# Buffer depth of the value-projection tile in the hand-scheduled full-attention pipeline

A Trainium2 kernel in Tile, reviewed for correctness before it was run.

## The reference

~~~python
import numpy as np
import jax
import jax.numpy as jnp
def _softmax(x, axis=-1):
    return jax.nn.softmax(x, axis=axis)
def _gelu(x):
    return jax.nn.gelu(x, approximate=True)
def _silu(x):
    return jax.nn.silu(x)
def _sigmoid(x):
    return jax.nn.sigmoid(x)
def _layernorm(x, axis=-1, eps=1e-05):
    m = jnp.mean(x, axis=axis, keepdims=True)
    v = jnp.var(x, axis=axis, keepdims=True)
    return (x - m) / jnp.sqrt(v + eps)
def _scatter_add(tgt, idx, src, axis=0):
    return tgt.at[idx].add(src)
def _segment_sum(src, seg, n):
    return jax.ops.segment_sum(src, seg, n)
kernel_name = 'mk_hybrid_d1_jaxref_r8_c8e238'
def setup_inputs(seed: int=0):
    np.random.seed(seed)
    _w = jnp.asarray
    def _L0_attn_a_setup():
        import jax, jax.numpy as jnp
        import numpy as np
        BATCH, SEQ, D_MODEL, N_HEADS, D_HEAD = (2, 256, 256, 16, 128)
        ATTN_SCALE = np.sqrt(D_HEAD).astype(np.float32)
        IGNORE = jnp.float32(-100000.0)
        key = jax.random.key(seed)
        ks = jax.random.split(key, 5)
        init = 1.0 / np.sqrt(D_MODEL)
        return {'x': jax.random.normal(ks[0], (BATCH, SEQ, D_MODEL), jnp.float32), 'W_Q': jax.random.normal(ks[1], (N_HEADS, D_MODEL, D_HEAD), jnp.float32) * init, 'W_K': jax.random.normal(ks[2], (N_HEADS, D_MODEL, D_HEAD), jnp.float32) * init, 'W_V': jax.random.normal(ks[3], (N_HEADS, D_MODEL, D_HEAD), jnp.float32) * init, 'W_O': jax.random.normal(ks[4], (N_HEADS, D_HEAD, D_MODEL), jnp.float32) * init, 'b_Q': jnp.zeros((N_HEADS, D_HEAD), jnp.float32), 'b_K': jnp.zeros((N_HEADS, D_HEAD), jnp.float32), 'b_V': jnp.zeros((N_HEADS, D_HEAD), jnp.float32), 'b_O': jnp.zeros((D_MODEL,), jnp.float32)}
    _L0_attn_a_in = _L0_attn_a_setup()
    def _L0_attn_b_setup():
        import jax, jax.numpy as jnp
        import numpy as np
        EMBED = 256
        HEADS = 16
        NOPE = 128
        VDIM = 128
        ROPE = 64
        Q_HEAD = NOPE + ROPE
        KV_RANK = 64
        BASE = 10000.0
        def _rope(x, offset=0):
            d = x.shape[-1]
            n = x.shape[-2]
            theta = BASE ** (-2.0 * jnp.arange(d // 2, dtype=jnp.float32) / d)
            pos = jnp.arange(n, dtype=jnp.float32) + offset
            ang = pos[:, None] * theta[None, :]
            cos, sin = (jnp.cos(ang), jnp.sin(ang))
            x1 = x[..., 0::2]
            x2 = x[..., 1::2]
            o1 = x1 * cos - x2 * sin
            o2 = x1 * sin + x2 * cos
            return jnp.stack([o1, o2], axis=-1).reshape(x.shape)
        key = jax.random.key(seed)
        ks = jax.random.split(key, 6)
        b, n = (2, 256)
        s = lambda fin: 1.0 / np.sqrt(fin)
        return {'x': jax.random.normal(ks[0], (b, n, EMBED), jnp.float32), 'Wqa': jax.random.normal(ks[1], (EMBED, 64), jnp.float32) * s(EMBED), 'Wqb': jax.random.normal(ks[2], (64, HEADS * Q_HEAD), jnp.float32) * s(64), 'Wkva': jax.random.normal(ks[3], (EMBED, KV_RANK + ROPE), jnp.float32) * s(EMBED), 'Wkvb': jax.random.normal(ks[4], (KV_RANK, HEADS * (NOPE + VDIM)), jnp.float32) * s(KV_RANK), 'Wout': jax.random.normal(ks[5], (HEADS * VDIM, EMBED), jnp.float32) * s(HEADS * VDIM)}
    _L0_attn_b_in = _L0_attn_b_setup()
    def _L0_ffn_setup():
        import jax, jax.numpy as jnp
        import numpy as np
        L, B, D = (256, 1, 256)
        H = 16
        DK, DV = (D // 2, D)
        HDK, HDV = (DK // H, DV // H)
        RATIO = 2
        BASE = 10000.0
        EPS = 1e-05
        def _apply_rotary(x, cos, sin):
            d2 = x.shape[-1] // 2
            x1, x2 = (x[..., :d2], x[..., d2:])
            return jnp.concatenate([x1 * cos - x2 * sin, x2 * cos + x1 * sin], axis=-1)
        key = jax.random.key(seed)
        ks = jax.random.split(key, 8)
        s = 0.02
        return {'x': jax.random.normal(ks[0], (L, B, D), jnp.float32), 'conv_w': jax.random.normal(ks[1], (D, 2), jnp.float32) * 0.5, 'Wq': jax.random.normal(ks[2], (D, DK), jnp.float32) * s, 'Wk': jax.random.normal(ks[3], (D, DK), jnp.float32) * s, 'Wv': jax.random.normal(ks[4], (D, DV), jnp.float32) * s, 'Wg': jax.random.normal(ks[5], (D, DV), jnp.float32) * s, 'router_w': jax.random.normal(ks[6], (H, HDV, RATIO), jnp.float32) * s, 'Wout': jax.random.normal(ks[7], (DV, D), jnp.float32) * s}
    _L0_ffn_in = _L0_ffn_setup()
    _d = {'L0_attn_a_x': _L0_attn_a_in['x'], 'L0_attn_a_W_Q': _L0_attn_a_in['W_Q'], 'L0_attn_a_W_K': _L0_attn_a_in['W_K'], 'L0_attn_a_W_V': _L0_attn_a_in['W_V'], 'L0_attn_a_W_O': _L0_attn_a_in['W_O'], 'L0_attn_a_b_Q': _L0_attn_a_in['b_Q'], 'L0_attn_a_b_K': _L0_attn_a_in['b_K'], 'L0_attn_a_b_V': _L0_attn_a_in['b_V'], 'L0_attn_a_b_O': _L0_attn_a_in['b_O'], 'L0_attn_b_Wqa': _L0_attn_b_in['Wqa'], 'L0_attn_b_Wqb': _L0_attn_b_in['Wqb'], 'L0_attn_b_Wkva': _L0_attn_b_in['Wkva'], 'L0_attn_b_Wkvb': _L0_attn_b_in['Wkvb'], 'L0_attn_b_Wout': _L0_attn_b_in['Wout'], 'L0_ffn_conv_w': _L0_ffn_in['conv_w'], 'L0_ffn_Wq': _L0_ffn_in['Wq'], 'L0_ffn_Wk': _L0_ffn_in['Wk'], 'L0_ffn_Wv': _L0_ffn_in['Wv'], 'L0_ffn_Wg': _L0_ffn_in['Wg'], 'L0_ffn_router_w': _L0_ffn_in['router_w'], 'L0_ffn_Wout': _L0_ffn_in['Wout']}
    _x0 = _d['L0_attn_a_x']
    _d['L0_attn_a_x'] = jax.random.normal(jax.random.fold_in(jax.random.key(seed), 1), (4, 512, 256), dtype=_x0.dtype)
    del _x0
    return _d
def reference(L0_attn_a_x, L0_attn_a_W_Q, L0_attn_a_W_K, L0_attn_a_W_V, L0_attn_a_W_O, L0_attn_a_b_Q, L0_attn_a_b_K, L0_attn_a_b_V, L0_attn_a_b_O, L0_attn_b_Wqa, L0_attn_b_Wqb, L0_attn_b_Wkva, L0_attn_b_Wkvb, L0_attn_b_Wout, L0_ffn_conv_w, L0_ffn_Wq, L0_ffn_Wk, L0_ffn_Wv, L0_ffn_Wg, L0_ffn_router_w, L0_ffn_Wout):
    def _L0_attn_a_ref(x, W_Q, W_K, W_V, W_O, b_Q, b_K, b_V, b_O):
        import jax, jax.numpy as jnp
        import numpy as np
        BATCH, SEQ, D_MODEL, N_HEADS, D_HEAD = (2, 256, 256, 16, 128)
        ATTN_SCALE = np.sqrt(D_HEAD).astype(np.float32)
        IGNORE = jnp.float32(-100000.0)
        q = jnp.einsum('bpd,hde->bphe', x, W_Q) + b_Q
        k = jnp.einsum('bpd,hde->bphe', x, W_K) + b_K
        v = jnp.einsum('bpd,hde->bphe', x, W_V) + b_V
        scores = jnp.einsum('bqhe,bkhe->bhqk', q, k) / ATTN_SCALE
        S = x.shape[1]
        causal = jnp.tril(jnp.ones((S, S), bool))
        scores = jnp.where(causal, scores, IGNORE)
        attn = jax.nn.softmax(scores, axis=-1)
        z = jnp.einsum('bkhe,bhqk->bqhe', v, attn)
        out = jnp.einsum('bqhe,hed->bqd', z, W_O) + b_O
        return out
    def _L0_attn_b_ref(x, Wqa, Wqb, Wkva, Wkvb, Wout):
        import jax, jax.numpy as jnp
        import numpy as np
        EMBED = 256
        HEADS = 16
        NOPE = 128
        VDIM = 128
        ROPE = 64
        Q_HEAD = NOPE + ROPE
        KV_RANK = 64
        BASE = 10000.0
        def _rope(x, offset=0):
            d = x.shape[-1]
            n = x.shape[-2]
            theta = BASE ** (-2.0 * jnp.arange(d // 2, dtype=jnp.float32) / d)
            pos = jnp.arange(n, dtype=jnp.float32) + offset
            ang = pos[:, None] * theta[None, :]
            cos, sin = (jnp.cos(ang), jnp.sin(ang))
            x1 = x[..., 0::2]
            x2 = x[..., 1::2]
            o1 = x1 * cos - x2 * sin
            o2 = x1 * sin + x2 * cos
            return jnp.stack([o1, o2], axis=-1).reshape(x.shape)
        b, n, _ = x.shape
        q = x @ Wqa @ Wqb
        q = q.reshape(b, n, HEADS, Q_HEAD).transpose(0, 2, 1, 3)
        q_nope, q_pe = (q[..., :NOPE], q[..., NOPE:])
        ckv = x @ Wkva
        compressed, k_pe = (ckv[..., :KV_RANK], ckv[..., KV_RANK:])
        k_pe = jnp.broadcast_to(k_pe[:, None], (b, HEADS, n, ROPE))
        kv = compressed @ Wkvb
        kv = kv.reshape(b, n, HEADS, NOPE + VDIM).transpose(0, 2, 1, 3)
        k_nope, v = (kv[..., :NOPE], kv[..., NOPE:])
        q_pe = _rope(q_pe)
        k_pe = _rope(k_pe)
        qf = jnp.concatenate([q_nope, q_pe], axis=-1)
        kf = jnp.concatenate([k_nope, k_pe], axis=-1)
        scale = 1.0 / np.sqrt(Q_HEAD)
        scores = jnp.einsum('bhnd,bhmd->bhnm', qf, kf) * scale
        causal = jnp.tril(jnp.ones((n, n), dtype=bool))
        scores = jnp.where(causal, scores, jnp.finfo(scores.dtype).min)
        attn = jax.nn.softmax(scores, axis=-1)
        out = jnp.einsum('bhnm,bhmd->bhnd', attn, v)
        out = out.transpose(0, 2, 1, 3).reshape(b, n, HEADS * VDIM)
        return out @ Wout
    def _L0_ffn_ref(x, conv_w, Wq, Wk, Wv, Wg, router_w, Wout):
        import jax, jax.numpy as jnp
        import numpy as np
        L, B, D = (256, 1, 256)
        H = 16
        DK, DV = (D // 2, D)
        HDK, HDV = (DK // H, DV // H)
        RATIO = 2
        BASE = 10000.0
        EPS = 1e-05
        def _apply_rotary(x, cos, sin):
            d2 = x.shape[-1] // 2
            x1, x2 = (x[..., :d2], x[..., d2:])
            return jnp.concatenate([x1 * cos - x2 * sin, x2 * cos + x1 * sin], axis=-1)
        x = jnp.transpose(x, (1, 0, 2))
        b, l, d = x.shape
        x_prev = jnp.pad(x, ((0, 0), (1, 0), (0, 0)))[:, :l]
        x = jax.nn.silu(x_prev * conv_w[:, 0] + x * conv_w[:, 1])
        q = jax.nn.silu(x @ Wq)
        k = x @ Wk
        v = x @ Wv
        g = x @ Wg
        q = q.reshape(b, l, H, HDK).transpose(0, 2, 1, 3)
        k = k.reshape(b, l, H, HDK).transpose(0, 2, 1, 3)
        v = v.reshape(b, l, H, HDV).transpose(0, 2, 1, 3)
        inv_freq = 1.0 / BASE ** (jnp.arange(0, HDK, 2, dtype=jnp.float32) / HDK)
        freqs = jnp.arange(l, dtype=jnp.float32)[:, None] * inv_freq[None, :]
        cos, sin = (jnp.cos(freqs), jnp.sin(freqs))
        q = _apply_rotary(q, cos, sin)
        k = _apply_rotary(k, cos, sin)
        logits = jnp.einsum('bhld,hdr->bhlr', v, router_w)
        scores = jax.nn.softmax(logits, axis=-1)
        onehot = jax.nn.one_hot(jnp.argmax(scores, axis=-1), RATIO, dtype=scores.dtype)
        masked_scores = scores * onehot
        masked_ind = onehot
        sum_ind = jnp.cumsum(masked_ind, axis=2)
        norm = jnp.where(sum_ind > 0, 1.0 / jnp.maximum(sum_ind, 1.0), 0.0)[..., None]
        q_exp = q[:, :, :, None, :] * masked_scores[..., None] * norm
        k_exp = k[:, :, :, None, :] * masked_ind[..., None]
        q_exp = q_exp.reshape(b, H, l, RATIO * HDK)
        k_exp = k_exp.reshape(b, H, l, RATIO * HDK)
        qk = jnp.einsum('bhld,bhmd->bhlm', q_exp, k_exp) * HDK ** (-0.5)
        mask = jnp.tril(jnp.ones((l, l), dtype=qk.dtype))
        qk = qk * mask
        o = jnp.einsum('bhlm,bhmd->bhld', qk, v)
        o = o.transpose(0, 2, 1, 3)
        mu = jnp.mean(o, axis=-1, keepdims=True)
        var = jnp.var(o, axis=-1, keepdims=True)
        o = (o - mu) / jnp.sqrt(var + EPS)
        out = jax.nn.silu(g) * o.reshape(b, l, d)
        out = out @ Wout
        return jnp.transpose(out, (1, 0, 2))
    x = L0_attn_a_x
    x = x + _L0_attn_a_ref(_layernorm(x, axis=-1), L0_attn_a_W_Q, L0_attn_a_W_K, L0_attn_a_W_V, L0_attn_a_W_O, L0_attn_a_b_Q, L0_attn_a_b_K, L0_attn_a_b_V, L0_attn_a_b_O)
    x = x + _L0_ffn_ref(_layernorm(x, axis=-1), L0_ffn_conv_w, L0_ffn_Wq, L0_ffn_Wk, L0_ffn_Wv, L0_ffn_Wg, L0_ffn_router_w, L0_ffn_Wout)
    x = x + _L0_attn_b_ref(_layernorm(x, axis=-1), L0_attn_b_Wqa, L0_attn_b_Wqb, L0_attn_b_Wkva, L0_attn_b_Wkvb, L0_attn_b_Wout)
    x = x + _L0_ffn_ref(_layernorm(x, axis=-1), L0_ffn_conv_w, L0_ffn_Wq, L0_ffn_Wk, L0_ffn_Wv, L0_ffn_Wg, L0_ffn_router_w, L0_ffn_Wout)
    return x
_drawn_inputs = setup_inputs
def setup_inputs(seed=0):
    import zlib
    import numpy as np
    out = dict(_drawn_inputs(seed))
    spreads = {'L0_attn_a_b_Q': (0.0, 0.1),
     'L0_attn_a_b_K': (0.0, 0.8),
     'L0_attn_a_b_V': (0.0, 0.1),
     'L0_attn_a_b_O': (0.0, 0.1)}
    factors = {'L0_ffn_conv_w': 8.0,
     'L0_ffn_Wq': 8.0,
     'L0_ffn_Wk': 8.0,
     'L0_ffn_Wv': 8.0,
     'L0_ffn_Wg': 8.0,
     'L0_ffn_router_w': 8.0,
     'L0_ffn_Wout': 8.0}
    for name, (base, spread) in spreads.items():
        noise = np.random.default_rng([zlib.crc32(name.encode()), seed]).standard_normal(out[name].shape)
        drawn = base * np.exp(spread * noise) if base else spread * noise
        out[name] = jnp.asarray(drawn.astype(out[name].dtype))
    for name, factor in factors.items():
        out[name] = (out[name] * factor).astype(out[name].dtype)
    return out
~~~

## The kernel before

This version deadlocked:

~~~text
DeadlockException: Deadlock detected!
Tile v_564 (needed by I-568, InstTensorCopy from kernel.py::170) is waiting for a slot of tag 'v' (without tag= or offset=, a tile's tag is its name) of pool 'a' (bufs=2); all of that tag's slots are held by v_243, v_305.
Tile ps_sc_600 (needed by I-601, InstMatmult from kernel.py::200) is waiting for a slot of tag 'sc' of pool 'psum' (bufs=3); all of that tag's slots are held by ps_sc_579, ps_sc_583, ps_sc_587.
If the tiles on a line above must be live at the same time, raise bufs= for their tag or give some of them another tag.
  line 840, in kernel: with tile.TileContext(nc) as tc:
~~~

~~~python
import math
from contextlib import ExitStack
import numpy as np
import concourse.bass as bass
import concourse.tile as tile
from concourse import mybir
from concourse._compat import with_exitstack
from concourse.masks import make_causal_mask, make_identity
F32 = mybir.dt.float32
AF = mybir.ActivationFunctionType
ALU = mybir.AluOpType
AX = mybir.AxisListType
PSUM = bass.MemoryType.PSUM
P = 128
B, S, D = 4, 512, 256
NT = S // P
DC = D // P
H = 16
DH = 128
RANK = 64
NOPE, ROPE, VDIM = 128, 64, 128
QHEAD = NOPE + ROPE
HDK, HDV = 8, 16
DK, DV = 128, 256
NIN = 2 * DK + 2 * DV + H
EPS = 1e-5
MASK = -1e30
@with_exitstack
def network(ctx: ExitStack, tc: tile.TileContext, ins: dict, out: bass.AP):
    nc = tc.nc
    const = ctx.enter_context(tc.tile_pool(name="const", bufs=1))
    xpool = ctx.enter_context(tc.tile_pool(name="x", bufs=1))
    xtpool = ctx.enter_context(tc.tile_pool(name="xT", bufs=6))
    lnpool = ctx.enter_context(tc.tile_pool(name="ln", bufs=2))
    psum = ctx.enter_context(tc.tile_pool(name="psum", bufs=1, space=PSUM))
    def ps_sc():
        return psum.tile([P, 512], F32, tag="sc", name="ps_sc", bufs=3)
    def ps_tp():
        return psum.tile([P, 512], F32, tag="tp", name="ps_tp", bufs=2)
    def ps_mm():
        return psum.tile([P, 512], F32, tag="mm", name="ps_mm", bufs=3)
    turn = [0]
    def evict(dst, src):
        turn[0] ^= 1
        if turn[0]:
            nc.vector.tensor_copy(dst, src)
        else:
            nc.scalar.copy(dst, src)
    x = [
        [xpool.tile([P, D], F32, tag=f"x{b}_{t}", name=f"x{b}_{t}") for t in range(NT)]
        for b in range(B)
    ]
    def load_x(b):
        for t in range(NT):
            nc.sync.dma_start(x[b][t], ins["x"][b, t * P : (t + 1) * P, :])
    load_x(0)
    ident = const.tile([P, P], F32, name="ident")
    make_identity(nc, ident)
    causal = const.tile([P, P], F32, name="causal")
    make_causal_mask(nc, causal, MASK)
    eps = const.tile([P, 1], F32, name="eps")
    nc.gpsimd.memset(eps, EPS)
    def normalise(tiles):
        n = len(tiles)
        stats = lnpool.tile([P, n, 6], F32, name="stats")
        mv = lnpool.tile([P, n, 2], F32, name="mv")
        for i, xt in enumerate(tiles):
            nc.vector.bn_stats(stats[:, i, :], xt)
            nc.vector.bn_aggr(mv[:, i, :], stats[:, i, :])
        std = lnpool.tile([P, n], F32, name="std")
        nc.scalar.activation(std, mv[:, :, 1], AF.Sqrt, bias=eps, scale=1.0)
        rstd = lnpool.tile([P, n], F32, name="rstd")
        nc.vector.reciprocal(rstd, std)
        normed = []
        for i, xt in enumerate(tiles):
            xn = lnpool.tile([P, D], F32, name="xn", bufs=4)
            nc.vector.tensor_scalar(
                xn, xt, mv[:, i, 0:1], rstd[:, i : i + 1], ALU.subtract, ALU.mult
            )
            normed.append(xn)
        return normed
    def transpose_in(normed, places):
        for xn, place in zip(normed, places):
            pt = ps_tp()
            for c in range(DC):
                nc.tensor.transpose(pt[:, c * P : (c + 1) * P], xn[:, c * P : (c + 1) * P], ident)
            evict(place, pt[:, : DC * P].rearrange("p (c s) -> p c s", c=DC))
    def layernorm_T(tiles, places):
        transpose_in(normalise(tiles), places)
    def tiles_of(xT):
        return [xT[:, :, t * P : (t + 1) * P] for t in range(NT)]
    def new_xT():
        return xtpool.tile([P, DC, S], F32, tag="xT", name="xT")
    def xT_of_batch(b):
        xT = new_xT()
        layernorm_T(x[b], tiles_of(xT))
        return xT
    Q = 32
    NQ = P // Q
    NB = NT * (NT + 1) // 2
    first_block = [k * NT - k * (k - 1) // 2 for k in range(NT)]
    def turn_squares(pr, sq, k):
        f, n = first_block[k], NT - k
        nc.vector.transpose(
            sq[:, :, f : f + n, :].rearrange("p j t b -> p t j b"),
            pr[:, k:, k * P : (k + 1) * P].rearrange("p t (j b) -> p t j b", b=Q),
        )
    def carry_squares(pT, sq):
        for i in range(NQ):
            for j in range(NQ):
                nc.sync.dma_start(pT[j * Q : (j + 1) * Q, i], sq[i * Q : (i + 1) * Q, j])
    def attend_values(pT, values):
        pz = ps_mm()
        z = pz.rearrange("p (i t b) -> p i t b", i=NQ, t=NT)
        for k in range(NT):
            f, n = first_block[k], NT - k
            nc.tensor.matmul(
                z[:, :, k:, :],
                lhsT=values[k],
                rhs=pT[:, :, f : f + n, :],
                start=(k == 0),
                stop=(k == NT - 1),
            )
        return pz
    def attention_full():
        HG = 4
        with tc.tile_pool(name="aw", bufs=1) as wp, tc.tile_pool(name="a", bufs=2) as ap:
            wq = [wp.tile([P, DC, HG * DH], F32, name=f"wq{g}", tag=f"wq{g}") for g in range(H // HG)]
            wk = [wp.tile([P, DC, HG * DH], F32, name=f"wk{g}", tag=f"wk{g}") for g in range(H // HG)]
            wv = [wp.tile([P, DC, HG * DH], F32, name=f"wv{g}", tag=f"wv{g}") for g in range(H // HG)]
            bias = wp.tile([P, 3, H], F32, name="bias")
            bo = wp.tile([P, D], F32, name="bo")
            wo = wp.tile([P, H, D], F32, name="wo")
            nc.sync.dma_start(bias, ins["a_b"])
            for g in range(H // HG):
                for w, name in ((wq, "a_wq"), (wk, "a_wk"), (wv, "a_wv")):
                    nc.sync.dma_start(w[g], ins[name][:, :, g * HG * DH : (g + 1) * HG * DH])
                if g == 0:
                    nc.sync.dma_start(bo, ins["a_bo"].partition_broadcast(P))
                    for b in range(1, B):
                        load_x(b)
            nc.sync.dma_start(wo, ins["a_wo"])
            mask = wp.tile([P, S], F32, name="mask_a")
            nc.gpsimd.memset(mask[:, : S - P], 0.0)
            nc.vector.tensor_copy(mask[:, S - P :], causal)
            scale = 1.0 / math.sqrt(DH)
            bq = wp.tile([P, H], F32, name="bq")
            nc.vector.tensor_scalar(bq, bias[:, 0, :], scale, None, ALU.mult)
            xTs, normed = {}, {}
            def take_bias(b):
                for t in range(NT):
                    nc.gpsimd.tensor_tensor(x[b][t], x[b][t], bo, ALU.add)
            for b in range(2):
                xTs[b] = xT_of_batch(b)
                take_bias(b)
            values, queries, keys, probs, squares, turned, zTs = {}, {}, {}, {}, {}, {}, {}
            def project_values(u, t):
                b, h = units[u]
                if t == 0:
                    values[u] = ap.tile([P, NT, HG * DH], F32, tag="v", name="v")
                pv = ps_mm()
                for c in range(DC):
                    nc.tensor.matmul(
                        pv,
                        lhsT=xTs[b][:, c, t * P : (t + 1) * P],
                        rhs=wv[h // HG][:, c, :],
                        start=(c == 0),
                        stop=(c == DC - 1),
                    )
                nc.scalar.copy(values[u][:, t, :], pv)
            def project(u, w):
                b, h = units[u]
                g, j = divmod(h, HG)
                ps = ps_mm()
                for c in range(DC):
                    nc.tensor.matmul(
                        ps,
                        lhsT=w[g][:, c, j * DH : (j + 1) * DH],
                        rhs=xTs[b][:, c, :],
                        start=(c == 0),
                        stop=(c == DC - 1),
                    )
                if w is wq:
                    queries[u] = ap.tile([P, S], F32, tag="qT", name="qT", bufs=2)
                    nc.scalar.activation(
                        queries[u], ps, AF.Identity, bias=bq[:, h : h + 1], scale=scale
                    )
                else:
                    keys[u] = ap.tile([P, S], F32, tag="kT", name="kT", bufs=2)
                    nc.vector.tensor_scalar(keys[u], ps, bias[:, 1, h : h + 1], None, ALU.add)
            def score(u, t):
                if t == 0:
                    pr = ap.tile([P, NT, S], F32, tag="probs", name="probs", bufs=2)
                    nmax = ap.tile([P, NT], F32, tag="nmax", name="nmax", bufs=4)
                    total = ap.tile([P, NT], F32, tag="total", name="total", bufs=4)
                    probs[u] = pr, nmax, total
                pr, nmax, total = probs[u]
                n = (t + 1) * P
                ps = ps_sc()
                nc.tensor.matmul(
                    ps[:, :n],
                    lhsT=queries[u][:, t * P : (t + 1) * P],
                    rhs=keys[u][:, :n],
                    start=True,
                    stop=True,
                )
                nc.vector.tensor_tensor_reduce(
                    ps[:, :n], ps[:, :n], mask[:, S - n :], -1.0, 3.0e38, ALU.add, ALU.min, nmax[:, t : t + 1]
                )
                nc.scalar.activation(
                    pr[:, t, :n],
                    ps[:, :n],
                    AF.Exp,
                    bias=nmax[:, t : t + 1],
                    scale=-1.0,
                    accum_out=total[:, t : t + 1],
                )
            def divide(u):
                pr, _, total = probs[u]
                inv = ap.tile([P, NT], F32, tag="inv", name="inv", bufs=4)
                nc.vector.reciprocal(inv, total)
                for t in range(NT):
                    n = (t + 1) * P
                    nc.gpsimd.tensor_scalar(
                        pr[:, t, :n], pr[:, t, :n], inv[:, t : t + 1], 1.0, ALU.mult, ALU.mult
                    )
            def turn_one(u, k):
                if k == 0:
                    squares[u] = ap.tile([P, NQ, NB, Q], F32, tag="squares", name="squares", bufs=2)
                turn_squares(probs[u][0], squares[u], k)
            def carry(u):
                turned[u] = ap.tile([P, NQ, NB, Q], F32, tag="probsT", name="probsT", bufs=3)
                carry_squares(turned[u], squares.pop(u))
            def mix(u):
                b, h = units[u]
                j = h % HG
                v = values[u - j]
                pz = attend_values(turned.pop(u), [v[:, k, j * DH : (j + 1) * DH] for k in range(NT)])
                zTs[u] = ap.tile([P, NT, NQ, Q], F32, tag="zT", name="zT", bufs=9)
                nc.vector.tensor_scalar(
                    zTs[u].rearrange("p t i b -> p i t b"),
                    pz.rearrange("p (i t b) -> p i t b", i=NQ, t=NT),
                    bias[:, 2, h : h + 1],
                    None,
                    ALU.add,
                )
            def output(u, t):
                b, h = units[u]
                po = ps_mm()
                for i in range(HG):
                    nc.tensor.matmul(
                        po[:, :D],
                        lhsT=zTs[u + i][:, t].rearrange("p i b -> p (i b)"),
                        rhs=wo[:, h + i, :],
                        start=(i == 0),
                        stop=(i == HG - 1),
                    )
                nc.vector.tensor_tensor(x[b][t], x[b][t], po[:, :D], ALU.add)
            done = []
            units = [(b, h) for b in range(B) for h in range(H)]
            n = len(units)
            with tc.manual_schedule():
                for t in range(NT):
                    project_values(0, t)
                project(0, wq)
                project(0, wk)
                for i in range(n + HG + 4):
                    now = i < n
                    if now:
                        for t in range(3):
                            score(i, t)
                    if 0 < i <= n:
                        for k in range(3):
                            turn_one(i - 1, k)
                    if i + 1 < n:
                        project(i + 1, wq)
                    if now:
                        score(i, 3)
                    if 0 < i <= n:
                        turn_one(i - 1, 3)
                        carry(i - 1)
                    if i + 1 < n:
                        project(i + 1, wk)
                    if now:
                        divide(i)
                    if i // HG * HG + HG < n:
                        project_values(i // HG * HG + HG, i % HG)
                    if 1 < i < n + 2:
                        mix(i - 2)
                    first = (i - HG - 2) // HG * HG
                    if 0 <= first < n:
                        output(first, (i - HG - 2) % HG)
                    b, h = divmod(i, H)
                    if b + 2 < B and h in (8, 9):
                        if h == 8:
                            normed[b + 2] = normalise(x[b + 2])
                            take_bias(b + 2)
                        else:
                            xTs[b + 2] = new_xT()
                            transpose_in(normed[b + 2], tiles_of(xTs[b + 2]))
                    if b and h == 6:
                        normed[b - 1] = normalise(x[b - 1])
                    if b and h == 7:
                        done.append(new_xT())
                        transpose_in(normed[b - 1], tiles_of(done[-1]))
        return done
    fw = {}
    def gated_weights():
        w_in = const.tile([P, DC, NIN], F32, name="w_in")
        nc.sync.dma_start(w_in[:, :, : NIN - H], ins["f_in"])
        w_out = const.tile([P, DC, D], F32, name="w_out")
        nc.sync.dma_start(w_out, ins["f_out"])
        conv = const.tile([P, DC, 2], F32, name="conv")
        nc.sync.dma_start(conv, ins["f_conv"])
        rot = const.tile([P, 2, B - 1, HDK // 2], F32, name="rot")
        nc.sync.dma_start(rot, ins["c_rot"].partition_broadcast(P))
        with tc.tile_pool(name="fprep", bufs=1) as pp:
            wvT = pp.tile([P, DC, D], F32, name="wvT")
            nc.sync.dma_start(wvT, ins["f_wvT"])
            rw = pp.tile([P, DC, 2], F32, name="rw")
            nc.sync.dma_start(rw, ins["f_router"])
            diff = pp.tile([P, DC], F32, name="diff")
            nc.vector.tensor_tensor(diff, rw[:, :, 0], rw[:, :, 1], ALU.subtract)
            per_head = pp.tile([P, DC, H], F32, name="per_head")
            nc.gpsimd.memset(per_head, 1.0)
            nc.gpsimd.affine_select(
                per_head, per_head, [[P, DC], [-HDV, H]], ALU.is_ge, 0.0, base=0, channel_multiplier=1
            )
            nc.gpsimd.affine_select(
                per_head, per_head, [[-P, DC], [HDV, H]], ALU.is_ge, 0.0, base=HDV - 1, channel_multiplier=-1
            )
            for c in range(DC):
                nc.vector.tensor_scalar(
                    per_head[:, c, :], per_head[:, c, :], diff[:, c : c + 1], None, ALU.mult
                )
            for d in range(DC):
                ps = ps_mm()
                for c in range(DC):
                    nc.tensor.matmul(
                        ps[:, :H],
                        lhsT=wvT[:, c, d * P : (d + 1) * P],
                        rhs=per_head[:, c, :],
                        start=(c == 0),
                        stop=(c == DC - 1),
                    )
                nc.vector.tensor_copy(w_in[:, d, NIN - H :], ps[:, :H])
        fw.update(w_in=w_in, w_out=w_out, conv=conv, rot=rot)
    def gated(xTs, after):
        w_in, w_out, conv, rot = fw["w_in"], fw["w_out"], fw["conv"], fw["rot"]
        with tc.tile_pool(name="f", bufs=2) as fp, tc.tile_pool(name="cx", bufs=B) as cp:
            cxs = []
            for l in range(B):
                cx = cp.tile([P, DC, S], F32, tag="cx", name="cx")
                for c in range(DC):
                    nc.vector.tensor_scalar(cx[:, c, :], xTs[l][:, c, :], conv[:, c, 1:2], None, ALU.mult)
                    if l:
                        nc.vector.scalar_tensor_tensor(
                            cx[:, c, :], xTs[l - 1][:, c, :], conv[:, c, 0:1], cx[:, c, :], ALU.mult, ALU.add
                        )
                nc.scalar.activation(cx, cx, AF.Silu)
                cxs.append(cx)
            def project(t):
                qkv = fp.tile([P, B, 512], F32, tag="qkv", name="qkv")
                gate = fp.tile([P, B, DV], F32, tag="gate", name="gate")
                dl = fp.tile([P, B, H], F32, tag="dl", name="dl")
                for l in range(B):
                    pa, pb = ps_sc(), ps_mm()
                    for ps, lo, hi in ((pa, 0, 512), (pb, 512, NIN)):
                        for c in range(DC):
                            nc.tensor.matmul(
                                ps[:, : hi - lo],
                                lhsT=cxs[l][:, c, t * P : (t + 1) * P],
                                rhs=w_in[:, c, lo:hi],
                                start=(c == 0),
                                stop=(c == DC - 1),
                            )
                    nc.scalar.activation(qkv[:, l, :DK], pa[:, :DK], AF.Silu)
                    nc.scalar.copy(qkv[:, l, DK:], pa[:, DK:])
                    nc.scalar.activation(gate[:, l, :], pb[:, :DV], AF.Silu)
                    nc.vector.tensor_copy(dl[:, l, :], pb[:, DV : DV + H])
                return qkv, gate, dl
            def rotate(qkv):
                n = B - 1
                qk = qkv[:, 1:, : 2 * DK].rearrange("p l (a f j) -> p l a f j", f=2, j=HDK // 2)
                groups = 2 * DK // HDK
                part = [P, n, groups, HDK // 2]
                lo, hi = qk[:, :, :, 0, :], qk[:, :, :, 1, :]
                cos = rot[:, 0].unsqueeze(2).to_broadcast(part)
                sin = rot[:, 1].unsqueeze(2).to_broadcast(part)
                tmp = [fp.tile(part, F32, tag=f"rot{i}", name=f"rot{i}", bufs=1) for i in range(4)]
                for dst, a, b in ((0, lo, cos), (1, hi, sin), (2, hi, cos), (3, lo, sin)):
                    nc.gpsimd.tensor_tensor(tmp[dst], a, b, ALU.mult)
                nc.gpsimd.tensor_tensor(lo, tmp[0], tmp[1], ALU.subtract)
                nc.gpsimd.tensor_tensor(hi, tmp[2], tmp[3], ALU.add)
            first = [0, 4, 7, 9]
            NP = 10
            def weigh(dl):
                r = fp.tile([P, B, H], F32, tag="r", name="r")
                nc.vector.tensor_scalar(r, dl, -(2.0**-25), None, ALU.is_ge)
                e = fp.tile([P, NP, H], F32, tag="e", name="e")
                for m in range(B):
                    n = B - m
                    nc.vector.tensor_tensor(
                        e[:, first[m] : first[m] + n, :],
                        r[:, m:, :],
                        r[:, m : m + 1, :].to_broadcast([P, n, H]),
                        ALU.is_equal,
                    )
                count = fp.tile([P, B, H], F32, tag="count", name="count")
                nc.vector.tensor_copy(count, e[:, 0:B, :])
                for m in range(1, B):
                    nc.vector.tensor_tensor(
                        count[:, m:, :], count[:, m:, :], e[:, first[m] : first[m] + B - m, :], ALU.add
                    )
                score = fp.tile([P, B, H], F32, tag="score", name="score")
                nc.vector.scalar_tensor_tensor(score, dl, -1.0, dl, ALU.mult, ALU.max)
                nc.scalar.activation(score, score, AF.Sigmoid)
                coef = fp.tile([P, B, H], F32, tag="coef", name="coef")
                nc.vector.reciprocal(coef, count)
                nc.vector.scalar_tensor_tensor(coef, coef, HDK**-0.5, score, ALU.mult, ALU.mult)
                for m in range(B):
                    pair = e[:, first[m] : first[m] + B - m, :]
                    nc.vector.tensor_tensor(pair, pair, coef[:, m:, :], ALU.mult)
                return e
            def mix(qkv, gate, e):
                prod = fp.tile([P, NP, DK], F32, tag="prod", name="prod", bufs=1)
                for m in range(B):
                    n = B - m
                    nc.vector.tensor_tensor(
                        prod[:, first[m] : first[m] + n, :],
                        qkv[:, m:, :DK],
                        qkv[:, m : m + 1, DK : 2 * DK].to_broadcast([P, n, DK]),
                        ALU.mult,
                    )
                a = fp.tile([P, NP, H], F32, tag="a", name="a")
                nc.vector.tensor_reduce(
                    a, prod.rearrange("p n (h d) -> p n h d", d=HDK), AX.X, ALU.add
                )
                nc.vector.tensor_tensor(a, a, e, ALU.mult)
                o = fp.tile([P, B, DV], F32, tag="o", name="o")
                for m in range(B):
                    n = B - m
                    dst = o if m == 0 else fp.tile([P, n, DV], F32, tag="part", name="part")
                    nc.vector.tensor_tensor(
                        dst.rearrange("p n (h d) -> p n h d", d=HDV),
                        qkv[:, m : m + 1, 2 * DK :]
                        .rearrange("p n (h d) -> p n h d", d=HDV)
                        .to_broadcast([P, n, H, HDV]),
                        a[:, first[m] : first[m] + n, :].unsqueeze(3).to_broadcast([P, n, H, HDV]),
                        ALU.mult,
                    )
                    if m:
                        nc.vector.tensor_tensor(o[:, m:, :], o[:, m:, :], dst, ALU.add)
                og = o.rearrange("p l (h d) -> p (l h) d", d=HDV)
                mean = fp.tile([P, B * H], F32, tag="mean", name="mean")
                nc.vector.tensor_reduce(mean, og, AX.X, ALU.add)
                nc.vector.tensor_scalar(mean, mean, 1.0 / HDV, None, ALU.mult)
                nc.vector.tensor_tensor(
                    og, og, mean.unsqueeze(2).to_broadcast([P, B * H, HDV]), ALU.subtract
                )
                sq = fp.tile([P, B * H, HDV], F32, tag="sq", name="sq", bufs=1)
                nc.scalar.activation(sq, og, AF.Square)
                var = fp.tile([P, B * H], F32, tag="var", name="var")
                nc.vector.tensor_reduce(var, sq, AX.X, ALU.add)
                nc.scalar.activation(var, var, AF.Sqrt, bias=eps, scale=1.0 / HDV)
                rstd = fp.tile([P, B * H], F32, tag="hrstd", name="hrstd")
                nc.vector.reciprocal(rstd, var)
                nc.vector.tensor_tensor(
                    og, og, rstd.unsqueeze(2).to_broadcast([P, B * H, HDV]), ALU.mult
                )
                nc.gpsimd.tensor_tensor(o, o, gate, ALU.mult)
                return o
            def finish(t, o):
                for l in range(B):
                    pt = ps_tp()
                    for c in range(DC):
                        nc.tensor.transpose(
                            pt[:, c * P : (c + 1) * P], o[:, l, c * P : (c + 1) * P], ident
                        )
                    oT = fp.tile([P, DC * P], F32, tag="oT", name="oT")
                    nc.scalar.copy(oT, pt[:, : DC * P])
                    po = ps_mm()
                    for c in range(DC):
                        nc.tensor.matmul(
                            po[:, :D],
                            lhsT=oT[:, c * P : (c + 1) * P],
                            rhs=w_out[:, c, :],
                            start=(c == 0),
                            stop=(c == DC - 1),
                        )
                    nc.vector.tensor_tensor(x[l][t], x[l][t], po[:, :D], ALU.add)
                after(t)
            projected = project(0)
            for t in range(NT):
                qkv, gate, dl = projected
                if t + 1 < NT:
                    projected = project(t + 1)
                rotate(qkv)
                o = mix(qkv, gate, weigh(dl))
                finish(t, o)
    lw = {}
    OCT = H // 8
    def lowrank_weights(wp):
        wqa = wp.tile([P, DC, 2, RANK], F32, name="wqa")
        wkv = wp.tile([P, DC, 3, 2, RANK], F32, name="wkv")
        cos = wp.tile([P, S], F32, name="cos")
        sin = wp.tile([P, S], F32, name="sin")
        for i in range(2):
            half = slice(i * RANK, (i + 1) * RANK)
            nc.sync.dma_start(wqa[:, :, i, :], ins["b_wqa"])
            nc.sync.dma_start(
                wkv[:, :, :, i, :], ins["b_wkva"].rearrange("p c (j r) -> p c j r", r=RANK)
            )
            nc.sync.dma_start(cos[half], ins["c_cos"][RANK:])
            nc.sync.dma_start(sin[half], ins["c_sin"][RANK:])
        wq = wp.tile([P, OCT, 4, 2, RANK], F32, name="wqb")
        wqx = wp.tile([P, OCT, 4, 2, RANK], F32, name="wqx")
        pe = ins["b_wqpe"].rearrange("r i (o s p) d -> r i o s p d", s=2, p=4)
        for o in range(OCT):
            for s in range(2):
                nc.sync.dma_start(wq[RANK:, o, :, s, :], pe[:, 0, o, 1 - s])
                for i in range(2):
                    nc.sync.dma_start(wqx[i * RANK : (i + 1) * RANK, o, :, s, :], pe[:, 1, o, 1 - s])
        mask = wp.tile([P, S], F32, name="mask")
        nc.gpsimd.memset(mask[:, : S - 32], 0.0)
        for h in range(4):
            nc.vector.tensor_copy(mask[h * 32 : (h + 1) * 32, S - 32 :], causal[:32, :32])
        wvo = wp.tile([P, H // 2, D], F32, name="wvo")
        with tc.tile_pool(name="bprep", bufs=1) as pp:
            wqT = pp.tile([P, H, RANK], F32, name="wqT")
            nc.sync.dma_start(wqT, ins["b_wqT"])
            wkT = pp.tile([P, H, RANK], F32, name="wkT")
            nc.sync.dma_start(wkT, ins["b_wkT"])
            wvT = pp.tile([P, H, 2, RANK], F32, name="wvT2")
            for i in range(2):
                nc.sync.dma_start(wvT[:, :, i, :], ins["b_wvT"])
            wout = pp.tile([P, H, D], F32, name="wout")
            nc.sync.dma_start(wout, ins["b_wout"])
            for o in range(OCT):
                ps = ps_mm()
                for h in range(8):
                    nc.tensor.matmul(
                        ps[:RANK, h * RANK : (h + 1) * RANK],
                        lhsT=wqT[:, o * 8 + h, :],
                        rhs=wkT[:, o * 8 + h, :],
                        start=True,
                        stop=True,
                    )
                evict(
                    wq[:RANK, o],
                    ps[:RANK, :].rearrange("r (s p k) -> r p s k", s=2, p=4),
                )
            for h in range(H):
                ps = ps_mm()
                nc.tensor.matmul(
                    ps[:, :D],
                    lhsT=wvT[:, h].rearrange("p i r -> p (i r)"),
                    rhs=wout[:, h, :],
                    start=True,
                    stop=True,
                )
                quad, i, j = h // 4, (h % 4) // 2, h % 2
                half = slice(i * RANK, (i + 1) * RANK)
                evict(wvo[half, 2 * quad + j, :], ps[half, :D])
        lw.update(wqa=wqa, wkv=wkv, cos=cos, sin=sin, wq=wq, wqx=wqx, wvo=wvo, mask=mask)
    def attention_lowrank(xTs):
        wqa, wkv, cos, sin, wq, wqx, wvo, mask = (
            lw[k] for k in ("wqa", "wkv", "cos", "sin", "wq", "wqx", "wvo", "mask")
        )
        cos, sin = (w.rearrange("p (i q) -> p i q", q=32) for w in (cos, sin))
        scale = 1.0 / math.sqrt(QHEAD)
        lower, upper = slice(0, RANK), slice(RANK, P)
        done = []
        with tc.tile_pool(name="b", bufs=2) as bp, tc.tile_pool(name="bone", bufs=1) as op:
            probs = [op.tile([P, 4, (t + 1) * P], F32, name=f"probs{t}") for t in range(NT)]
            for t in range(NT):
                for i in range(3):
                    nc.gpsimd.memset(probs[t][:, i, t * P + (i + 1) * 32 :], 0.0)
            probsT = [
                op.tile([P, 2 * (i + 1), 2, S], F32, name=f"probsT{i}") for i in range(NT // 2)
            ]
            def rotated(first, second, ps):
                rank, straight, partner = (
                    p.rearrange("p (i q) -> p i q", q=32) for p in ps
                )
                nc.scalar.copy(first[lower], rank[lower])
                nc.scalar.copy(second[upper], rank[upper])
                t1 = bp.tile([P, S // 32, 32], F32, tag="turn1", name="turn1")
                nc.vector.tensor_tensor(t1, straight, cos, ALU.mult)
                t2 = bp.tile([P, S // 32, 32], F32, tag="turn2", name="turn2")
                nc.vector.tensor_tensor(t2, partner, sin, ALU.mult)
                nc.gpsimd.tensor_tensor(second[lower], t1[lower], t2[lower], ALU.add)
                nc.gpsimd.tensor_tensor(first[upper], t1[upper], t2[upper], ALU.add)
            batches = {}
            def compress(b):
                xT = xTs[b]
                qa = bp.tile([P, S], F32, tag="qa", name="qa")
                ps = ps_mm()
                for c in range(DC):
                    nc.tensor.matmul(
                        ps,
                        lhsT=wqa[:, c].rearrange("p i r -> p (i r)"),
                        rhs=xT[:, c, :],
                        start=(c == 0),
                        stop=(c == DC - 1),
                    )
                nc.scalar.activation(qa, ps, AF.Copy, scale=scale)
                pk = [ps_mm() for _ in range(3)]
                for i in range(3):
                    for c in range(DC):
                        nc.tensor.matmul(
                            pk[i],
                            lhsT=wkv[:, c, i].rearrange("p i r -> p (i r)"),
                            rhs=xT[:, c, :],
                            start=(c == 0),
                            stop=(c == DC - 1),
                        )
                keys = [bp.tile([P, S], F32, tag=f"kT{s}", name=f"kTb{s}") for s in range(2)]
                rotated(*(k.rearrange("p (i q) -> p i q", q=32) for k in keys), pk)
                val = bp.tile([P, NT, RANK], F32, tag="val", name="val")
                pc = ps_mm()
                for t in range(NT):
                    for c in range(DC):
                        nc.tensor.matmul(
                            pc[:, t * RANK : (t + 1) * RANK],
                            lhsT=xT[:, c, t * P : (t + 1) * P],
                            rhs=wkv[:, c, 0, 0, :],
                            start=(c == 0),
                            stop=(c == DC - 1),
                        )
                evict(val, pc[:, : NT * RANK].rearrange("p (t r) -> p t r", r=RANK))
                batches[b] = qa, keys, val
            queries = {}
            def project(b, o, p):
                if (b, o) not in queries:
                    queries[b, o] = [
                        bp.tile([P, S // 32, 4, 32], F32, tag=f"qT{s}", name=f"qTb{s}") for s in range(2)
                    ]
                qa = batches[b][0]
                pq = [ps_mm() for _ in range(3)]
                for ps, w, half in (
                    (pq[0], wq, lower),
                    (pq[1], wq, upper),
                    (pq[2], wqx, upper if p % 2 else lower),
                ):
                    nc.tensor.matmul(
                        ps,
                        lhsT=w[half, o, p].rearrange("r s k -> r (s k)"),
                        rhs=qa[half, :],
                        start=True,
                        stop=True,
                    )
                q = queries[b, o]
                rotated(q[0][:, :, p, :], q[1][:, :, p, :], pq)
            def scores(b, o, s, t):
                q, kT = queries[b, o][s], batches[b][1][s]
                width = (t + 1) * P
                per = min(4, S // width)
                nmax = bp.tile([P, 4], F32, tag="nmax", name="nmax", bufs=4)
                total = bp.tile([P, 4], F32, tag="total", name="total", bufs=4)
                for i in range(4):
                    if i % per == 0:
                        bank = ps_sc()
                    n = t * P + (i + 1) * 32
                    ps = bank[:, (i % per) * width : (i % per) * width + n]
                    nc.tensor.matmul(
                        ps,
                        lhsT=q[:, n // 32 - 1].rearrange("p h q -> p (h q)"),
                        rhs=kT[:, :n],
                        start=True,
                        stop=True,
                    )
                    nc.vector.tensor_tensor_reduce(
                        ps, ps, mask[:, S - n :], -1.0, 3.0e38, ALU.add, ALU.min, nmax[:, i : i + 1]
                    )
                    nc.scalar.activation(
                        probs[t][:, i, :n],
                        ps,
                        AF.Exp,
                        bias=nmax[:, i : i + 1],
                        scale=-1.0,
                        accum_out=total[:, i : i + 1],
                    )
                inv = bp.tile([P, 4], F32, tag="inv", name="inv", bufs=4)
                nc.vector.reciprocal(inv, total)
                for i in range(4):
                    n = t * P + (i + 1) * 32
                    nc.gpsimd.tensor_scalar(
                        probs[t][:, i, :n], probs[t][:, i, :n], inv[:, i : i + 1], 1.0, ALU.mult, ALU.mult
                    )
            quads = {}
            count = [0]
            def finish(b, o, s, t):
                pair, block = divmod(t, 2)
                pT = probsT[pair]
                for k in range(t + 1):
                    pt = ps_tp()
                    for i in range(4):
                        nc.tensor.transpose(
                            pt.rearrange("p (h i q) -> p h i q", h=4, i=4)[:, :, i, :],
                            probs[t][:, i, k * P : (k + 1) * P],
                            ident,
                        )
                    count[0] += 1
                    if count[0] % 3:
                        nc.scalar.copy(pT[:, k, block, :], pt)
                    else:
                        nc.vector.tensor_copy(pT[:, k, block, :], pt)
                if block == 0:
                    return
                val = batches[b][2]
                pz = ps_mm()
                for k in range(t + 1):
                    first = 0 if k < t else 1
                    for i in range(2):
                        nc.tensor.matmul(
                            pz[i * RANK : (i + 1) * RANK, first * 256 :],
                            lhsT=val[:, k, :],
                            rhs=pT[:, k, first:, i * 256 : (i + 1) * 256],
                            start=(k == 0),
                            stop=(k == t),
                        )
                quad = 2 * o + s
                if pair == 0:
                    quads[quad] = bp.tile([P, NT, 2 * P], F32, tag="zT", name="zTb", bufs=5)
                evict(quads[quad][:, t - 1 : t + 1, :].rearrange("p b n -> p (b n)"), pz)
                if quad < H // 4 - 1 or pair == 0:
                    return
                for tt in range(NT):
                    po = ps_mm()
                    for i in range(H // 2):
                        nc.tensor.matmul(
                            po[:, :D],
                            lhsT=quads[i // 2][:, tt, (i % 2) * P : (i % 2 + 1) * P],
                            rhs=wvo[:, i, :],
                            start=(i == 0),
                            stop=(i == H // 2 - 1),
                        )
                    nc.vector.tensor_tensor(x[b][tt], x[b][tt], po[:, :D], ALU.add)
                done.append(xT_of_batch(b))
            LAG = 2
            octets = [(b, o) for b in range(B) for o in range(OCT)]
            units = [(b, o, s, t) for b, o in octets for s in range(2) for t in range(NT)]
            compress(0)
            for p in range(4):
                project(0, 0, p)
            for i, (b, o, s, t) in enumerate(units):
                nxt = i // 8 + 1
                if nxt < len(octets):
                    if octets[nxt][1] == 0 and i % 8 == 0:
                        compress(b + 1)
                    if i % 2:
                        project(*octets[nxt], (i % 8) // 2)
                scores(b, o, s, t)
                if i >= LAG:
                    finish(*units[i - LAG])
            for u in units[-LAG:]:
                finish(*u)
        return done
    gated_in = attention_full()
    gated_weights()
    with tc.tile_pool(name="bw", bufs=1) as bw:
        lowrank_weights(bw)
        lowrank_in = []
        def norm_next(t):
            if t == 0:
                lowrank_in.extend(new_xT() for _ in range(B))
            layernorm_T(
                [x[b][t] for b in range(B)],
                [lowrank_in[b][:, :, t * P : (t + 1) * P] for b in range(B)],
            )
        gated(gated_in, norm_next)
        gated_in = attention_lowrank(lowrank_in)
    def store(t):
        for b in range(B):
            nc.sync.dma_start(out[b, t * P : (t + 1) * P, :], x[b][t])
    gated(gated_in, store)
def _constants():
    f = np.float32
    j = np.arange(ROPE // 2, dtype=f)
    theta = f(10000.0) ** (f(-2.0) * j / f(ROPE))
    ang = (np.arange(S, dtype=f)[None, :] * theta[:, None].astype(f)).astype(f)
    c, s = np.cos(ang).astype(f), np.sin(ang).astype(f)
    cos = np.concatenate([np.ones((RANK, S), f), c, c])
    sin = np.concatenate([np.zeros((RANK, S), f), -s, s])
    inv = f(1.0) / f(10000.0) ** (np.arange(0, HDK, 2, dtype=f) / f(HDK))
    ang = (np.arange(1, B, dtype=f)[:, None] * inv[None, :].astype(f)).astype(f)
    rot = np.stack([np.cos(ang), np.sin(ang)]).astype(f)
    return {"c_cos": cos, "c_sin": sin, "c_rot": rot}
def _layout(inp):
    def rows(w):
        return w.reshape(-1, P, w.shape[-1]).transpose(1, 0, 2)
    def a(name):
        return np.asarray(inp[name])
    def heads(w):
        return w.transpose(1, 0, 2).reshape(D, H * DH)
    wqb = a("L0_attn_b_Wqb").reshape(RANK, H, QHEAD)
    wkvb = a("L0_attn_b_Wkvb").reshape(RANK, H, NOPE + VDIM)
    wkva = a("L0_attn_b_Wkva")
    pe = wkva[:, RANK:]
    even, odd = np.arange(0, ROPE, 2), np.arange(1, ROPE, 2)
    straight, swapped = np.concatenate([even, odd]), np.concatenate([odd, even])
    qpe = wqb[:, :, NOPE:]
    wv = a("L0_ffn_Wv")
    laid = {
        "x": a("L0_attn_a_x"),
        "a_wq": rows(heads(a("L0_attn_a_W_Q"))),
        "a_wk": rows(heads(a("L0_attn_a_W_K"))),
        "a_wv": rows(heads(a("L0_attn_a_W_V"))),
        "a_wo": a("L0_attn_a_W_O").transpose(1, 0, 2),
        "a_b": np.stack([a("L0_attn_a_b_Q").T, a("L0_attn_a_b_K").T, a("L0_attn_a_b_V").T], axis=1),
        "a_bo": a("L0_attn_a_b_O"),
        "b_wqa": rows(a("L0_attn_b_Wqa")),
        "b_wkva": rows(np.concatenate([wkva[:, :RANK], pe[:, straight], pe[:, swapped]], axis=1)),
        "b_wqpe": np.stack([qpe[:, :, straight], qpe[:, :, swapped]], axis=1),
        "b_wqT": wqb[:, :, :NOPE].transpose(2, 1, 0),
        "b_wkT": wkvb[:, :, :NOPE].transpose(2, 1, 0),
        "b_wvT": wkvb[:, :, NOPE:].transpose(2, 1, 0),
        "b_wout": rows(a("L0_attn_b_Wout")),
        "f_in": rows(np.concatenate([a("L0_ffn_Wq"), a("L0_ffn_Wk"), wv, a("L0_ffn_Wg")], axis=1)),
        "f_wvT": rows(wv.T),
        "f_router": rows(a("L0_ffn_router_w").reshape(DV, 2)),
        "f_out": rows(a("L0_ffn_Wout")),
        "f_conv": rows(a("L0_ffn_conv_w")),
    }
    laid.update(_constants())
    return {k: np.ascontiguousarray(v) for k, v in laid.items()}
def kernel(**inputs):
    import concourse.bacc as bacc
    from concourse.bass_utils import run_bass_kernel_spmd
    laid = _layout(inputs)
    nc = bacc.Bacc("TRN2", target_bir_lowering=False, num_devices=1)
    arrays, ins = {}, {}
    for name, v in laid.items():
        arrays[f"in_{name}_dram"] = v
        ins[name] = nc.dram_tensor(
            f"in_{name}_dram", v.shape, mybir.dt.from_np(v.dtype), kind="ExternalInput"
        ).ap()
    out = nc.dram_tensor("out_0_dram", (B, S, D), F32, kind="ExternalOutput").ap()
    with tile.TileContext(nc) as tc:
        network(tc, ins, out)
    r = run_bass_kernel_spmd(nc, [arrays], core_ids=[0])
    return r.results[0]["out_0_dram"]
~~~

## The change

The first attention layer runs as a hand-ordered software pipeline over 64 (batch, head) units. It projects values for four heads at a time, one sequence tile per step, ahead of the units that use them. Each unit's probabilities are turned by 32x32 vector transposes plus DMAs and mixed with the values two steps later. The change gives the value tile a third slot, so the next group's projection can begin while the previous group is still being mixed.

~~~diff
--- before.py
+++ after.py
@@ -156,9 +156,9 @@
             values, queries, keys, probs, squares, turned, zTs = {}, {}, {}, {}, {}, {}, {}
             def project_values(u, t):
                 b, h = units[u]
                 if t == 0:
-                    values[u] = ap.tile([P, NT, HG * DH], F32, tag="v", name="v")
+                    values[u] = ap.tile([P, NT, HG * DH], F32, tag="v", name="v", bufs=3)
                 pv = ps_mm()
                 for c in range(DC):
                     nc.tensor.matmul(
                         pv,
~~~

## The check

The check is the build for the chip, then a run in the instruction-level simulator with its race detector on. The run must end, and the outputs must be finite and agree with the reference within bounds. The ways it can end:

A. it passes
B. a data race: two accesses to the same memory (SBUF, PSUM or DRAM) that nothing orders, a PSUM bank conflict among them
C. a semaphore race: a wait that different increments can meet, or an increment or clear that is not ordered with a wait and can change what the wait sees
D. deadlock or hang: instructions wait on each other for ever, whether the build finds the cycle, the simulator stops, or the run times out
E. NaN or inf turns up in an output or on the way
F. wrong values: finite, but they differ from the reference by more than the check allows
G. a read of memory that was never written or still holds another tile's data, or an access out of bounds
H. the build refuses the kernel: no space, an operand or instruction that the hardware rules do not allow, or a check of the builder such as low-precision accumulation
I. the chip stops the program with an error

## The review, before the run

**The reported cycle.** `project_values(i // HG * HG + HG, i % HG)` first writes `values[8]` at step 4. `mix(i - 2)` reads `values[0]` at steps 2 to 5. With two slots, ScalarE waited for `mix(3)`, which sits on TensorE behind `score(5, 3)`, which needs ScalarE. With three slots, `values[g+12]` is first written at step g+8 and `values[g]` is last read at step g+5. This cycle is closed.

**Other slots in the manual order.** A slot is safe if every use of the old tile precedes the first write of its successor.
- `qT`, `kT` (2): unit i+1 is written at step i; unit i-1 is last read at step i-1. Safe.
- `probs` (2): written at step i; unit i-2 is last read by `turn_one` at step i-1. Safe.
- `squares` (2): written at step u+1; unit u-2 is carried at step u-1. Safe.
- `probsT` (3): written at step u+1; unit u-3 is mixed at step u-1. Safe.
- `zT` (9): written at step u+2; unit u-9 is last read by step u. Safe.
- `xT` (6): the seventh and eighth tiles, `done[2]` and `done[3]`, reuse batches 0 and 1, finished long before.
- `xn` (4): each `normalise` is consumed by the next step's `transpose_in`. Safe.
- PSUM: 3 `sc` + 2 `tp` + 3 `mm` = 8 banks, each evicted inside its own call.

**Values and layout.**
- `turn_squares` gives sq[i·32+a, j, blk, b] = P[q=i·32+b, key=j·32+a]. `carry_squares` moves that to pT[j·32+a, i, blk, b], which is what `attend_values` contracts.
- Only the written triangle of `pr` is read, because t ≥ k.
- The k=0 matmul has `start` and covers all 512 columns. Later ones accumulate on subsets.
- The negated score with a `min` accumulator gives exp(s − max). `b_V` is added after normalisation, which is correct.
- Outputs of batch b finish at step 16b+21, before its normalise at 16b+22. The last transpose is at step 71, the final trip.

**Ordering.** The 16 DMAs per unit, the in-place GpSimd divide and the `x[b][t]` updates all go through tracked tiles. No unordered pair was found.

**SBUF space, the least trusted place.** Bytes per partition while pools `aw` and `a` are open:
- `const`: ident 512, causal 512, eps 32, `w_in` 2·784·4 = 6272, `w_out` 2048, conv 32, rot 96: 9504.
- `x`: 16 × 1024 = 16384.
- `xT`: 6 × 4096 = 24576.
- `ln`: 4 × 1024 plus 384 of statistics = 4480.
- `aw`: twelve weight tiles 49152, `wo` 16384, mask 2048, `bo` 1024, biases 256: 68864.
- `a`: `v` 3 × 8192 = 24576, `qT` and `kT` 8192, `probs` 16384, `squares` 10240, `probsT` 15360, `zT` 9 × 2048 = 18432, small tiles 384: 93568.

The total is 217376 bytes, or 212.3 KiB. The Trainium skill's SBUF page gives 224 KiB active per partition, less 16 KiB of DMA-descriptor scratch, so about 208 KiB (212992 bytes). The sum is over by about 4.3 KiB. With two `v` slots it was 209184 bytes, which fits, so the earlier version could get as far as its deadlock.

One doubt remains. `w_in`, `w_out`, `conv` and `rot` (8448 bytes) are requested from `const` only in `gated_weights()`, after `a` has closed. If a pool grew lazily, the attention phase would need 208928 bytes and fit. But addresses are assigned after the whole trace, and `const` stays open throughout, so its full size is most likely reserved beneath `a`.

Later phases are smaller: low-rank attention comes to about 198 KiB and the gated layers to about 157 KiB.

Chances: A 35%, B 2%, C 1%, D 5%, E 1%, F 3%, G 1%, H 51%, I 1%.

Forecast: H

## The result

The version was refused by the build.

~~~text
ValueError: Not enough space for pool "a" with 91.375 kb per partition, max_allocated=0 in MemoryType.SB. There was 86.9375 kb per partition left
  Pool allocated at kernel.py:127
  line 841, in kernel: network(tc, ins, out)
~~~

## The repair

A later version passed the same check. Against the failing version:

~~~diff
--- before.py
+++ after.py
@@ -229,7 +229,7 @@
                     squares[u] = ap.tile([P, NQ, NB, Q], F32, tag="squares", name="squares", bufs=2)
                 turn_squares(probs[u][0], squares[u], k)
             def carry(u):
-                turned[u] = ap.tile([P, NQ, NB, Q], F32, tag="probsT", name="probsT", bufs=3)
+                turned[u] = ap.tile([P, NQ, NB, Q], F32, tag="probsT", name="probsT", bufs=2)
                 carry_squares(turned[u], squares.pop(u))
             def mix(u):
                 b, h = units[u]
~~~

## Why

**The fault.** The change gives the value tile a third slot: `tag="v", name="v", bufs=3`. One tile is `[P, NT, HG * DH]` in F32, which is 4 · 512 · 4 = 8192 bytes per partition. Pool `a` therefore grows by 8 KiB, and the SBUF did not have 8 KiB to spare beside the pools open at the same time.

**Pool `a`, bytes per partition, tags times slots.**

| Tag | Slots × size | Bytes |
|---|---|---|
| `v` | 3 × 8192 | 24576 |
| `qT` and `kT` | 4 × 2048 | 8192 |
| `probs` | 2 × 8192 | 16384 |
| `squares` | 2 × 5120 | 10240 |
| `probsT` | 3 × 5120 | 15360 |
| `zT` | 9 × 2048 | 18432 |
| `nmax`, `total`, `inv` | 12 × 32 (padded) | 384 |

The sum is 93568 bytes, or 91.375 KiB, which is exactly the figure in the message. The message leaves 86.9375 KiB, so the pool is 4.4375 KiB (4544 bytes) too large.

With two `v` slots the pool was 83.375 KiB and had 3.5625 KiB to spare. That is why the earlier version got as far as its deadlock.

**Where the rest went.** The tiles of `const`, `x`, `xT`, `ln` and `aw` come to 123808 bytes in the review's count. If 208 KiB are usable, the message implies 123968. The 160 bytes between them are not explained by anything shown.

The count includes the 8448 bytes of `w_in`, `w_out`, `conv` and `rot`, which are requested only in `gated_weights()`. Without them about 95 KiB would have been left, and `a` would have fitted. So `const` was charged at its full size.

**The repair.** One line changes: `probsT` goes from `bufs=3` to `bufs=2`. This frees 4 · 10 · 32 · 4 = 5120 bytes, or 5 KiB. Pool `a` becomes 86.375 KiB and fits with 0.5625 KiB left. The repaired version keeps `bufs=3` on `v`, so it removes the space fault without withdrawing the change.

It is a true cure, because two slots of `probsT` are enough in the written order. `carry(i - 1)` first writes `turned[u]` at step u+1. `mix(i - 2)` read `turned[u-2]` at step u, one step earlier. Within step u+1, `turned[u-1]` is still waiting for its `mix`, so two tiles are live in the written order. With one slot `carry(u)` would wait for a `mix` placed after it; whether that would still build was not tried. The passing run agrees.

**The earlier deadlock.** In code order, the first write of `values[8]` comes at step 4, in `project_values`. `mix(2)` follows later in that step and `mix(3)` in step 5, and both read `values[0]`. With two slots the write, a copy on ScalarE, waited for reads placed after it. `mix(3)` stands on TensorE behind `score(5, 3)`, whose `sc` slot waits for activations that stand behind that copy on ScalarE, and this closes the cycle. With three slots the write does not wait for them. The passing version keeps those three slots and neither deadlocks nor races.

**Not settled.** No run shows whether two `probsT` slots cost overlap: the DMAs of `carry(u)` must now wait for `mix(u-2)` instead of `mix(u-3)`. The meaning of `max_allocated=0` is not shown either.

## On a chip

As written, no program reaches the chip, because the build refuses to place the pool. The limit is real all the same: the Trainium skill's SBUF page leaves about 208 KiB usable of 224 KiB on trn2 after the DMA-descriptor scratch, so an overrun of about 4.4 KiB would have to come out of that scratch. What such a program would do is not shown.

## The review in hindsight

The review named the cause and chose the right letter. The deciding step was the byte table: its sum for `a`, "small tiles 384: 93568", is the 91.375 KiB of the message to the byte. Comparing with two `v` slots ("209184 bytes, which fits") also explained why the earlier version reached its deadlock.

Three small points. The estimate "over by about 4.3 KiB" was 160 bytes short of the reported 4.4375 KiB, so either a few bytes outside `a` went uncounted or slightly less than 208 KiB was usable.

The step "addresses are assigned after the whole trace" had no line of code behind it, and 35% stayed on A. The conclusion drawn from it, that `const` is reserved at full size, is borne out by the arithmetic. The exact moment of the check is not settled: the refusal was raised under `network(tc, ins, out)`, while the deadlock was raised at the `TileContext` line.

The slot line on `probsT` stopped at "Safe" with three slots. The same step count, one tile tighter, would have shown that two suffice and where the missing space could be found.

## What to carry to other kernels

When a deadlock is cured by raising `bufs=`, multiply the tile's bytes per partition by the added slots and compare with the room left beside every pool open at that time. Count a long-lived pool at its full size, including tiles requested only later. If the sum is over, count for each other tag how many tiles are live in the written order, and take the space from a tag that holds more slots than that.
